# A change to a kernel

A Trainium2 kernel in Tile. Each change is traced through the code before it is run; then its result is given, and at the end why.

## The inputs

The reference program's inputs, by name, type and shape:

~~~text
L0_attn_x: float32 [8, 512, 128]
L0_attn_W_in: float32 [4, 128, 776]
L0_attn_conv_w: float32 [4, 512, 4]
L0_attn_conv_b: float32 [4, 512]
L0_attn_dt_bias: float32 [4, 8]
L0_attn_A_log: float32 [4, 8]
L0_attn_D: float32 [4, 8]
L0_attn_gate_norm_w: float32 [4, 256]
L0_attn_W_out: float32 [4, 256, 128]
L0_attn_block_norm_w: float32 [4, 128]
L0_attn_final_norm_w: float32 [128]
L0_ffn_norm_weight: float32 [128]
L0_ffn_router_w: float32 [8, 128]
L0_ffn_sw1: float32 [128, 512]
L0_ffn_sb1: float32 [512]
L0_ffn_sw2: float32 [512, 128]
L0_ffn_sb2: float32 [128]
L0_ffn_ew1: float32 [8, 128, 512]
L0_ffn_eb1: float32 [8, 512]
L0_ffn_ew2: float32 [8, 512, 128]
L0_ffn_eb2: float32 [8, 128]
L0_c: float32 [8, 128]
L0_wmod: float32 [128, 768]
~~~

## The kernel

This version passes the check below. Parts that the changes do not touch are left out, as marked.

~~~python
from contextlib import ExitStack
import concourse.bass as bass
import concourse.tile as tile
from concourse import mybir
from concourse._compat import with_exitstack
from concourse.masks import make_identity
F32 = mybir.dt.float32
AF = mybir.ActivationFunctionType
ALU = mybir.AluOpType
AX = mybir.AxisListType
PSUM = bass.MemoryType.PSUM
P = 128
# ... lines 13 to 18 stand in the diff
    ctx: ExitStack,
    tc: tile.TileContext,
    x: bass.AP,
    W_in: bass.AP,
    conv_w: bass.AP,
    conv_b: bass.AP,
    dt_bias: bass.AP,
    A_log: bass.AP,
    D: bass.AP,
    gate_w: bass.AP,
    W_out: bass.AP,
    block_w: bass.AP,
    final_w: bass.AP,
    ffn_w: bass.AP,
    router_w: bass.AP,
    sw1: bass.AP,
    sb1: bass.AP,
    sw2: bass.AP,
    sb2: bass.AP,
    ew1: bass.AP,
    eb1: bass.AP,
    ew2: bass.AP,
    eb2: bass.AP,
    c: bass.AP,
    wmod: bass.AP,
    out: bass.AP,
):
    nc = tc.nc
    B, L, DM = x.shape
    NL, _, NPROJ = W_in.shape
    DI = W_out.shape[1]
    NH = D.shape[1]
    E, _, FH = ew1.shape
    NC = L // Q
    NB = DI // P
    NX = NB + 2
    KT = conv_w.shape[2]
    HB = P // HD
# ... lines 57 to 62 stand in the diff
    norm = ctx.enter_context(tc.tile_pool(name="norm", bufs=2))
    cT = const.tile([P, B], F32, name="cT")
    wm = const.tile([P, 6 * DM], F32, name="wm")
    bw = const.tile([P, NL], F32, name="bw")
    gw = const.tile([P, NL, NB], F32, name="gw")
    cw = const.tile([P, NL, NX, KT], F32, name="cw")
    cbias = const.tile([P, NL, NX], F32, name="cbias")
    dtb = const.tile([P, NL, NH], F32, name="dtb")
    negA = const.tile([P, NL, NH], F32, name="negA")
    Dch = const.tile([P, NL, NB], F32, name="Dch")
    fw = const.tile([P, DM], F32, name="fw")
    nw = const.tile([P, 1], F32, name="nw")
    hs = {}
    with nc.allow_non_contiguous_dma(reason="small parameters, laid out once"):
        nc.scalar.dma_start(cT, c.rearrange("b d -> d b"))
        nc.scalar.dma_start(wm, wmod)
        nc.gpsimd.dma_start(bw, block_w.rearrange("l p -> p l"))
        nc.gpsimd.dma_start(cw, conv_w.rearrange("l (k p) t -> p l k t", p=P))
        nc.gpsimd.dma_start(cbias, conv_b.rearrange("l (k p) -> p l k", p=P))
    ident = const.tile([P, P], F32, name="ident")
    make_identity(nc, ident)
    ones = const.tile([P, P], F32, name="ones")
    nc.gpsimd.memset(ones, 1.0)
    upto = const.tile([P, P], F32, name="upto")
# ... lines 87 to 92 stand in the diff
    nc.scalar.activation(sc, cT, AF.Silu)
    scb = const.tile([P, B, P], F32, name="scb")
    nc.vector.tensor_copy(scb, sc.unsqueeze(2).to_broadcast([P, B, P]))
    with nc.allow_non_contiguous_dma(reason="small parameters, laid out once"):
        nc.gpsimd.dma_start(
            dtb.rearrange("p l h -> p (l h)"),
# ... lines 99 to 110 left out
        nc.gpsimd.dma_start(fw, final_w.partition_broadcast(P))
        nc.gpsimd.dma_start(nw, ffn_w.unsqueeze(1))
    def step(gen):
        return gen is not None and next(gen, gen) is not gen
    def finish(gen):
        while step(gen):
            pass
# ... lines 118 to 123 stand in the diff
        rs = small.tile([P, NC], F32, tag="rs", name=f"rs{name}")
        for s in range(NC):
            nc.vector.bn_stats(st[:, s, :], xt[:, s, :])
        for s in range(NC):
            nc.vector.bn_aggr(mv[:, s, :], st[:, s, :])
        yield
        rsqrt(rs, mv[:, :, 1], 1.0, 1e-5)
        yield
        for s in range(NC):
            nc.vector.tensor_scalar(
                ht[:, s, :], xt[:, s, :], mv[:, s, 0:1], rs[:, s : s + 1], ALU.subtract, ALU.mult
            )
        nc.vector.tensor_mul(ht, ht, scale.unsqueeze(1).to_broadcast([P, NC, DM]))
        nc.vector.tensor_add(ht, ht, shift.unsqueeze(1).to_broadcast([P, NC, DM]))
        yield
# ... lines 139 to 147 stand in the diff
        yield
        hn = norm.tile([P, NC, DM], F32, tag="hn", name=f"hn{name}")
        for s in range(NC):
            nc.scalar.activation(hn[:, s, :], ht[:, s, :], AF.Copy, scale=rs[:, s : s + 1])
        for _ in range(rest):
            yield
        pt = bank(f"pt{name}")
        for s in range(NC):
            nc.tensor.transpose(pt[:, s * P : (s + 1) * P], hn[:, s, :], ident)
        hT = pool.tile([P, L], F32, tag="hT", name=f"hT{name}")
# ... lines 158 to 181 stand in the diff
        Wi, Wo, dg = {}, {}, {}
        hT, sz, xbc, px, pz = {}, {}, {}, {}, {}
        vs, us, rr, ww, dts, aa, pcs, cums, edec, dtd, crow, ecum = ({} for _ in range(12))
        dV, Ms, xTs, xds, xes, pg, py, st, gs, sqs, po = ({} for _ in range(11))
        def load_weights(l):
            Wi[l] = wp.tile([P, NPROJ], F32, tag="Wi", name=f"Wi{l}")
            nc.sync.dma_start(Wi[l], W_in[l])
            Wo[l] = wp.tile([P, NB, DM], F32, tag="Wo", name=f"Wo{l}")
            nc.sync.dma_start(Wo[l], W_out[l].rearrange("(k p) m -> p k m", p=P))
        def scale_weights(l):
            dg[l] = wp.tile([P, NB, P], F32, tag="dg", name=f"dg{l}")
            for k in range(NB):
# ... lines 194 to 205 stand in the diff
            hs[b] = ht
            yield from layernorm_mod(xt, md[:, 1, :], md[:, 0, :], ht, f"A{b}")
            yield from rms_transposed(b, 1e-5, bw[:, 0:1], f"A{b}", pbank, htp)
            hT[b] = hTs.pop(b)
        def renorm(u):
            l, b = divmod(u, B)
            yield from rms_transposed(b, 1e-5, bw[:, l + 1 : l + 2], f"_{u}", pbank, htp, NC - 2)
            hT[u + B] = hTs.pop(b)
        def project_x(v, k):
            l = v // B
            px[v, k] = pbank(f"px{v}_{k}")
            c0 = DI + k * P
            nc.tensor.matmul(px[v, k][:, :L], Wi[l][:, c0 : c0 + P], hT[v], start=True, stop=True)
        def project_z(v):
            l = v // B
            for k in range(NB):
                pz[v, k] = pbank(f"pz{v}_{k}")
                nc.tensor.matmul(pz[v, k][:, :L], Wi[l][:, k * P : (k + 1) * P], hT[v], start=True, stop=True)
        def conv_first(v, k):
# ... lines 225 to 227 left out
            nc.scalar.activation(
# ... lines 229 to 231 left out
                bias=cbias[:, l, k : k + 1],
                scale=cw[:, l, k, KT - 1 : KT],
# ... lines 234 to 244 left out
        def silu(v):
            sz[v] = szp.tile([P, NB, L], F32, tag="sz", name=f"sz{v}")
            for k in range(NB):
                nc.scalar.activation(sz[v][:, k, :], pz.pop((v, k))[:, :L], AF.Silu)
            nc.scalar.activation(xbc[v], xbc[v], AF.Silu)
        def project_dt(v):
            l = v // B
            g, bi = divmod(v, GROUP)
            pp = pbank(f"pdt{v}")
            for s in range(NC):
                nc.tensor.matmul(
                    pp[:, s * NH : (s + 1) * NH], hT[v][:, s * P : (s + 1) * P], Wi[l][:, DT0:], start=True, stop=True
                )
            if bi == 0:
                vs[g] = grp.tile([P, GROUP, n], F32, tag="v", name=f"v{g}")
            nc.vector.tensor_add(
                vs[g][:, bi, :].rearrange("p (s h) -> p s h", h=NH),
                pp[:, :n].rearrange("p (s h) -> p s h", h=NH),
# ... lines 263 to 269 stand in the diff
            m = GROUP * n
# ... lines 271 to 278 stand in the diff
            nc.vector.tensor_mul(r, q[:, 1, :], rec)
            nc.vector.tensor_mul(q[:, 2, :], q[:, 1, :], rec)
            nc.vector.scalar_tensor_tensor(w, q[:, 2, :], 0.25, r, ALU.mult, ALU.mult)
        def softplus_c(g):
            m = GROUP * n
            w = ww[g]
            u = pbank(f"spc{g}")[:, :m]
            nc.vector.tensor_scalar(u, w, 1.0 / 15, 1.0 / 13, ALU.mult, ALU.add)
            nc.vector.tensor_mul(u, u, w)
            for k in range(5, 2, -1):
                to = us[g] if k == 3 else u
                nc.vector.scalar_tensor_tensor(to, u, 1.0 / (2 * k + 1), w, ALU.add, ALU.mult)
        def softplus_d(g):
            l = g * GROUP // B
            m = GROUP * n
            r, w, v = rr.pop(g), ww.pop(g), vs.pop(g).rearrange("p g n -> p (g n)")
            u = pbank(f"spd{g}")[:, :m]
# ... lines 296 to 315 left out
        def sums_b(g):
            m = GROUP * n
            pc = pcs.pop(g)
            cums[g] = grp.tile([P, m], F32, tag="cum", name=f"cum{g}")
# ... lines 320 to 335 left out
        def decay_rows(i):
            u, s, g, h0 = where(i)
            dV[i] = df.tile([P, NH, Q], F32, tag="dV", name=f"dV{i}")
# ... lines 339 to 353 left out
        def decay_mask(i):
            nc.gpsimd.affine_select(
                out=dV[i],
                in_=dV[i],
                pattern=[[0, NH], [1, Q]],
                compare_op=ALU.is_ge,
                fill=-200.0,
                base=0,
                channel_multiplier=-1,
# ... lines 363 to 368 left out
        def transposes(i):
# ... lines 370 to 372 left out
            pt = psX.tile([P, 512], F32, tag="x", name=f"ptx{i}")
            for k in range(w // P):
                nc.tensor.transpose(pt[:, k * P : (k + 1) * P], xbc[u][:, k, t], ident)
            xTs[i] = w3.tile([P, DI + P], F32, tag="xT", name=f"xT{i}")
            nc.scalar.copy(xTs[i][:, :w], pt[:, :w])
        def weigh(i):
            u, s, g, h0 = where(i)
            xv = xTs[i][:, :DI].rearrange("p (h d) -> p h d", d=HD)
            xds[i] = w3.tile([P, NH, HD], F32, tag="xd", name=f"xd{i}")
            nc.gpsimd.tensor_mul(xds[i], xv, dts[g][:, h0 : h0 + NH].unsqueeze(2).to_broadcast([P, NH, HD]))
            if s < NC - 1:
                xes[i] = wk.tile([P, NH, HD], F32, tag="xe", name=f"xe{i}")
                nc.gpsimd.tensor_mul(
                    xes[i], xv, dtd[g][:, h0 : h0 + NH].unsqueeze(2).to_broadcast([P, NH, HD])
                )
        def gram(i):
            u, s, g, h0 = where(i)
            t = item_slice(i)
# ... lines 391 to 398 stand in the diff
            py[i] = psY.tile([P, 2 * NB, Q], F32, tag="y", name=f"py{i}")
            if s:
                for k in range(NB):
                    nc.tensor.matmul(
                        py[i][:, k, :],
                        st[i - 1][:, k * P : (k + 1) * P],
                        xbc[u][:, NB + 1, t],
# ... lines 406 to 409 left out
            if s < NC - 1:
                nc.tensor.matmul(
                    py[i][:, NB:, :],
                    xTs[i][:, DI:],
                    xes.pop(i).rearrange("p h d -> p (h d)"),
                    start=(s == 0),
                    stop=True,
                    skip_group_check=True,
                )
            xTs.pop(i)
        def state_decay(i):
# ... lines 421 to 427 stand in the diff
                    st[i - 1].rearrange("p (h d) -> p h d", d=HD),
                    edec[g][:, 1, h0 : h0 + NH].unsqueeze(2).to_broadcast([P, NH, HD]),
                )
        def state_next(i):
            u, s, g, h0 = where(i)
            if s:
                nc.vector.tensor_mul(py[i][:, :NB, :], py[i][:, :NB, :], ecum[u][:, :, s - 1, :])
            if s == NC - 1:
                return
            new = py[i][:, NB:, :].rearrange("p k q -> p (k q)")
            if s == 0:
                nc.scalar.copy(st[i], new)
            else:
                nc.vector.tensor_add(st[i], st[i], new)
        def chunk_out(i):
            u, s, g, h0 = where(i)
            l = u // B
            t = item_slice(i)
            xd, M = xds.pop(i), Ms.pop(i)
            for k in range(NB):
# ... lines 448 to 455 left out
                for j in range(HB):
                    h = k * HB + j
                    nc.tensor.matmul(
                        py[i][j * HD : (j + 1) * HD, k, :],
                        xd[:, h, :],
                        M[:, h, :],
                        start=False,
                        stop=True,
                        skip_group_check=True,
# ... lines 465 to 471 stand in the diff
            nc.scalar.activation(sqs[i], gs[i], AF.Square)
        def project_out(i):
            l = i // NC // B
            g, sq = gs.pop(i), sqs.pop(i)
            pp = psO.tile([P, 512], F32, tag="o", name=f"po{i}")
            for k in range(NB):
                nc.tensor.matmul(pp[:, DM : DM + 1], sq[:, k, :], ones[:, 0:1], start=(k == 0), stop=(k == NB - 1))
            for k in range(NB):
                nc.tensor.matmul(pp[:, :DM], g[:, k, :], Wo[l][:, k, :], start=(k == 0), stop=(k == NB - 1))
            po[i] = pp
        def out_scale(i):
            rs = small.tile([P, 1], F32, tag="rg", name=f"rg{i}")
            nc.vector.tensor_scalar(rs, po[i][:, DM : DM + 1], 1.0 / DI, 1e-5, ALU.mult, ALU.add)
            nc.gpsimd.tensor_tensor(rs, rs, mhalf[:, 0:1], ALU.pow)
            po[i] = po[i], rs
        def out_add(i):
            pp, rs = po.pop(i)
            b, s = i // NC % B, i % NC
            nc.vector.scalar_tensor_tensor(hs[b][:, s, :], pp[:, :DM], rs, hs[b][:, s, :], ALU.mult, ALU.add)
        def item(i):
            return 0 <= i < NI
        def unit(v):
            return 0 <= v < U
        def group_stages(p, stages):
            for stage, late in stages:
                q, r = divmod(p - late, NC)
                if r == 0 and unit(q) and q % GROUP == GROUP - 1:
                    stage(q // GROUP)
        actx.enter_context(tc.manual_schedule())
# ... lines 501 to 506 stand in the diff
            if (p + 2 * NC) % (NC * B) == 0 and unit(p // NC + 2):
                load_weights((p // NC + 2) // B)
            if p % (NC * B) == NC and unit(v):
                scale_weights(v // B)
            if p == NC:
                nc.scalar.activation(negA, negA, AF.Exp)
                nc.scalar.mul(negA, negA, -1.0)
            if (p + EARLY) % NC == 0 and 0 <= (p + EARLY) // NC < B:
                gens[(p + EARLY) // NC] = enter((p + EARLY) // NC)
            if t % NC == 3 and unit(t // NC - 1) and t // NC - 1 + B < U:
                gens[t // NC - 1 + B] = renorm(t // NC - 1)
# ... lines 518 to 553 left out
            if unit(vc):
                conv_tap(vc, jc, 2)
                conv_tap(vc, jc, 3)
                px.pop((vc, jc))
            for key in list(gens):
                if not step(gens[key]):
                    del gens[key]
            if j == 1 and unit(v):
                project_dt(v)
            group_stages(p, ((softplus_a, 2), (softplus_b, 3), (softplus_c, 5), (softplus_d, 6), (sums_b, 7)))
            if unit(v):
                project_x(v, j)
                conv_first(v, j)
            if j == 0 and unit(v - 1):
# ... lines 568 to 726 stand in the diff
    "L0_attn_conv_w",
    "L0_attn_conv_b",
    "L0_attn_dt_bias",
    "L0_attn_A_log",
    "L0_attn_D",
# ... lines 732 to 748 left out
def kernel(**inputs):
# ... lines 750 to 756 left out
    for name in _INS:
        a = _np.ascontiguousarray(inputs[name])
        arrays[f"in_{name}_dram"] = a
        args.append(
            nc.dram_tensor(f"in_{name}_dram", a.shape, _mybir.dt.from_np(a.dtype), kind="ExternalInput").ap()
        )
    shape = inputs["L0_attn_x"].shape
    args.append(nc.dram_tensor("out_0_dram", shape, _mybir.dt.float32, kind="ExternalOutput").ap())
# ... lines 765 to 768 left out
~~~

## The check

Each version is built for the chip and then run in the instruction-level simulator with its race detector on. The run must end, and the outputs must be finite and agree with the reference within bounds. A version can fail by a data race, a semaphore race, a deadlock, NaN or inf, wrong values, a read of memory that it has not written, or a refusal by the build. The simulator fills memory that was never written with NaN and refuses most reads of bytes that still belong to an earlier tile. Tile gives a tile its slot at its first write; tiles of one tag take their slots in the order in which the code first writes them, while other ready work may be reordered; a deadlock over slots is found when the kernel is built. The race detector takes semaphore waits and drains, with what follows from them, as order. Queue order serves between TensorE's matmuls and transposes, except in the row-tile case below; on another engine it does not order a compute instruction's write after an earlier compute instruction's read, whatever the distance. It also counts as data races, when nothing orders them, two engines on one PSUM bank and 32-partition quadrant, reads included; two matmuls from different row tiles of one tiling mode into one bank and quadrant; and two Pool instructions in which different Q7 cores both read or both write the same 16 partitions, the cores being counted from each operand's start partition. A wait on an engine's compute instruction covers its earlier compute instructions. Most reads of SBUF or PSUM bytes last written under another tensor's name are refused, padding included.

## Change 1, to the kernel above

~~~diff
--- before.py
+++ after.py
@@ -13,6 +13,7 @@
 Q = 128
 HD = 32
 GROUP = 2
+TT = 256
 LEAD = 4
 @with_exitstack
 def adaln_mamba_moe(
@@ -57,6 +58,10 @@
     FK = FH // P
     DT0 = NPROJ - NH
     E1 = E + 1
+    T = B * L
+    ER = T
+    NT = (2 * T + E * (TT - 1)) // TT
+    RW = DM + 2
     const = ctx.enter_context(tc.tile_pool(name="const", bufs=1))
     stay = ctx.enter_context(tc.tile_pool(name="stay", bufs=B))
     small = ctx.enter_context(tc.tile_pool(name="small", bufs=4))
@@ -87,6 +92,7 @@
     nc.gpsimd.affine_select(
         out=upto, in_=ones, pattern=[[1, P]], compare_op=ALU.is_ge, fill=0.0, base=0, channel_multiplier=-1
     )
+    unread = const.tile([P, DM], F32, name="unread")
     mhalf = const.tile([P, NC], F32, name="mhalf")
     nc.gpsimd.memset(mhalf, -0.5)
     sc = const.tile([P, B], F32, name="sc")
@@ -118,6 +124,9 @@
     def rsqrt(dst, src, scale, eps):
         nc.gpsimd.tensor_scalar(dst, src, scale, eps, ALU.mult, ALU.add)
         nc.gpsimd.tensor_tensor(dst, dst, mhalf[:, : dst.shape[1]], ALU.pow)
+    def squares(ht, ss):
+        for s in range(NC):
+            nc.scalar.activation(unread, ht[:, s, :], AF.Square, accum_out=ss[:, s : s + 1])
     def layernorm_mod(xt, scale, shift, ht, name):
         st = small.tile([P, NC, 6], F32, tag="st", name=f"st{name}")
         mv = small.tile([P, NC, 2], F32, tag="mv", name=f"mv{name}")
@@ -139,9 +148,7 @@
     def rms_transposed(b, eps, wcol, name, bank, pool, rest=1):
         ht = hs[b]
         ss = small.tile([P, NC], F32, tag="ss", name=f"ss{name}")
-        sq = norm.tile([P, NC, DM], F32, tag="hn", name=f"sqh{name}")
-        for s in range(NC):
-            nc.scalar.activation(sq[:, s, :], ht[:, s, :], AF.Square, accum_out=ss[:, s : s + 1])
+        squares(ht, ss)
         yield
         rs = small.tile([P, NC], F32, tag="rs", name=f"rr{name}")
         rsqrt(rs, ss, 1.0 / DM, eps)
@@ -158,24 +165,194 @@
         nc.scalar.activation(hT, pt[:, :L], AF.Copy, scale=wcol)
         hTs[b] = hT
     hTs = {}
+    fp = ctx.enter_context(tc.tile_pool(name="fp", bufs=1))
+    fx = ctx.enter_context(tc.tile_pool(name="fx", bufs=B))
+    frow = ctx.enter_context(tc.tile_pool(name="frow", bufs=3))
+    f1 = ctx.enter_context(tc.tile_pool(name="f1", bufs=1))
+    f2 = ctx.enter_context(tc.tile_pool(name="f2", bufs=2))
+    lists = ctx.enter_context(tc.tile_pool(name="lists", bufs=1, space=bass.MemoryType.DRAM))
+    rwT = fp.tile([P, E], F32, name="rwT")
+    b1 = fp.tile([P, E1, FK], F32, name="b1")
+    between = fp.tile([1, 1], F32, name="between")
+    b2 = fp.tile([E1, DM], F32, name="b2")
+    w1s = fp.tile([P, FH], F32, name="w1s")
+    w2s = fp.tile([P, FK, DM], F32, name="w2s")
+    rank = fp.tile([P, E], F32, name="rank")
+    below = fp.tile([P, P], F32, name="below")
+    base = fp.tile([P, NC, E], F32, name="base")
+    tok = fp.tile([P, NC], F32, name="tok")
+    blank = fp.tile([P, 2, RW], F32, name="blank")
+    taken = [fp.tile([P, E], F32, name="cum0")]
+    xg = lists.tile([E * ER + TT, RW], F32, name="xg")
+    yg = lists.tile([2 * T + NT * TT, DM], F32, name="yg")
+    def prepare_experts():
+        with nc.allow_non_contiguous_dma(reason="small parameters, laid out once"):
+            nc.sync.dma_start(rwT, router_w.rearrange("e d -> d e"))
+            nc.sync.dma_start(b1[:, :E, :], eb1.rearrange("e (k p) -> p e k", p=P))
+            nc.sync.dma_start(b1[:, E, :], sb1.rearrange("(k p) -> p k", p=P))
+        nc.sync.dma_start(b2[:E, :], eb2)
+        nc.sync.dma_start(b2[E:, :], sb2.unsqueeze(0))
+        nc.sync.dma_start(w1s, sw1)
+        nc.sync.dma_start(w2s, sw2.rearrange("(k p) o -> p k o", p=P))
+        for e in range(E):
+            nc.gpsimd.memset(rank[:, e : e + 1], float(E - e))
+            nc.gpsimd.memset(base[:, :, e], float(e * ER))
+        nc.gpsimd.memset(taken[0], 0.0)
+        nc.gpsimd.memset(blank, 0.0)
+        exact = dict(allow_small_or_imprecise_dtypes=True)
+        yield
+        nc.gpsimd.tensor_sub(below, upto, ident)
+        nc.gpsimd.iota(tok, pattern=[[1, NC]], base=0, channel_multiplier=NC, **exact)
+        nc.gpsimd.iota(blank[:, :, DM + 1], pattern=[[1, 2]], base=2 * T, channel_multiplier=2, **exact)
+        for e in range(E + 1):
+            yield
+            n = ER if e < E else TT
+            nc.sync.dma_start(
+                xg[e * ER : e * ER + n, :].rearrange("(n p s) w -> p n (s w)", p=P, s=2),
+                blank.rearrange("p s w -> p (s w)").unsqueeze(1).to_broadcast([P, n // TT, 2 * RW]),
+            )
+        yield
+    gbs, xs, shared_in, scatters, late = {}, {}, {}, [], {}
+    def rejoin(b):
+        pm = pbank(f"pmF{b}")
+        nc.tensor.matmul(pm[:, : 4 * DM], scb[:, b, :], wm[:, 2 * DM :], start=True, stop=True)
+        pv = pm[:, : 4 * DM].rearrange("p (k d) -> p k d", d=DM)
+        gates = pv[:, 0:4:3, :]
+        yield
+        h = hs[b]
+        md = norm.tile([P, 2, DM], F32, tag="md", name=f"mdF{b}")
+        mag = f1.tile([P, 2, DM], F32, tag="mag", name=f"mag{b}")
+        sgn = f1.tile([P, 2, DM], F32, tag="sgn", name=f"sgn{b}")
+        nc.scalar.activation(mag, gates, AF.Abs)
+        nc.scalar.copy(md[:, 0, :], pv[:, 1, :])
+        nc.scalar.activation(md[:, 1, :], pv[:, 2, :], AF.Copy, bias=1.0)
+        ss = small.tile([P, NC], F32, tag="ss", name=f"ssF{b}")
+        squares(h, ss)
+        yield
+        nc.vector.tensor_scalar(sgn, gates, 0.0, 2.0, ALU.is_ge, ALU.mult)
+        nc.vector.tensor_scalar_max(mag, mag, 0.25)
+        gb = fx.tile([P, DM], F32, tag="gb", name=f"gb{b}")
+        gbs[b] = gb
+        ga = f1.tile([P, DM], F32, tag="ga", name=f"ga{b}")
+        nc.vector.scalar_tensor_tensor(ga, sgn[:, 0, :], -1.0, mag[:, 0, :], ALU.add, ALU.mult)
+        nc.vector.scalar_tensor_tensor(gb, sgn[:, 1, :], -1.0, mag[:, 1, :], ALU.add, ALU.mult)
+        nc.vector.tensor_mul(ga, ga, fw)
+        rs = small.tile([P, NC], F32, tag="rs", name=f"rrF{b}")
+        rsqrt(rs, ss, 1.0 / DM, 1e-5)
+        yield
+        for s in range(NC):
+            nc.vector.scalar_tensor_tensor(h[:, s, :], h[:, s, :], rs[:, s : s + 1], ga, ALU.mult, ALU.mult)
+        nc.vector.tensor_add(xs[b], xs[b], h)
+        yield from layernorm_mod(xs[b], md[:, 1, :], md[:, 0, :], h, f"F{b}")
+        ss = small.tile([P, NC], F32, tag="ss", name=f"ssG{b}")
+        squares(h, ss)
+        yield
+        rs = small.tile([P, NC], F32, tag="rs", name=f"rrG{b}")
+        rsqrt(rs, ss, 1.0 / DM, 1e-8)
+        yield
+        while scatters and scatters[0][0] <= b - 3:
+            scatter(*scatters.pop(0)[1:])
+        rows = [frow.tile([P, NC, RW], F32, tag=f"row{c}", name=f"row{c}_{b}") for c in range(2)]
+        for s in range(NC):
+            nc.scalar.activation(rows[0][:, s, :DM], h[:, s, :], AF.Copy, scale=rs[:, s : s + 1])
+        yield
+        pt = pbank(f"ptF{b}")
+        for s in range(NC):
+            nc.tensor.transpose(pt[:, s * P : (s + 1) * P], rows[0][:, s, :DM], ident)
+        nc.vector.tensor_copy(rows[1][:, :, :DM], rows[0][:, :, :DM])
+        yield
+        hT = h.rearrange("p s d -> p (s d)")
+        nc.scalar.activation(hT, pt[:, :L], AF.Copy, scale=nw)
+        yield
+        pr = pbank(f"pr{b}")
+        for s in range(NC):
+            nc.tensor.matmul(pr[:, s * E : (s + 1) * E], hT[:, s * P : (s + 1) * P], rwT, start=True, stop=True)
+        yield
+        def t3(tag):
+            return f2.tile([P, NC, E], F32, tag=tag, name=f"{tag}{b}")
+        def t2(tag):
+            return f2.tile([P, NC], F32, tag=tag, name=f"{tag}{b}")
+        def wide(col):
+            return col.unsqueeze(2).to_broadcast([P, NC, E])
+        p = t3("prob")
+        nc.scalar.activation(p.rearrange("p s e -> p (s e)"), pr[:, : NC * E], AF.Exp, scale=-1.0)
+        yield
+        rk = rank.unsqueeze(1).to_broadcast([P, NC, E])
+        nc.vector.tensor_scalar_add(p, p, 1.0)
+        nc.vector.reciprocal(p, p)
+        def first_largest(src, n):
+            m, r, oh = t2(f"m{n}"), t2(f"r{n}"), t3(f"oh{n}")
+            nc.vector.tensor_reduce(m, src, AX.X, ALU.max)
+            nc.vector.tensor_tensor(oh, src, wide(m), ALU.is_equal)
+            nc.vector.tensor_mul(oh, oh, rk)
+            nc.vector.tensor_reduce(r, oh, AX.X, ALU.max)
+            nc.vector.tensor_tensor(oh, oh, wide(r), ALU.is_equal)
+            return m, oh
+        m1, oh1 = first_largest(p, 1)
+        rest = t3("rest")
+        nc.vector.scalar_tensor_tensor(rest, oh1, -2.0, p, ALU.mult, ALU.add)
+        m2, oh2 = first_largest(rest, 2)
+        mx, before = t3("mx"), t3("before")
+        nc.vector.tensor_add(mx, oh1, oh2)
+        nc.vector.tensor_copy(before[:, 0, :], taken[b])
+        for s in range(1, NC):
+            nc.vector.tensor_add(before[:, s, :], before[:, s - 1, :], mx[:, s - 1, :])
+        taken.append(fp.tile([P, E], F32, name=f"cum{b + 1}"))
+        nc.vector.tensor_add(taken[b + 1], before[:, NC - 1, :], mx[:, NC - 1, :])
+        yield
+        den = t2("den")
+        nc.vector.scalar_tensor_tensor(den, m1, 1e-6, m2, ALU.add, ALU.add)
+        nc.vector.reciprocal(den, den)
+        cm = fx.tile([P, NC, E1], F32, tag="cm", name=f"cm{b}")
+        nc.vector.memset(cm[:, :, E:], 1.0)
+        nc.vector.tensor_mul(p, mx, p)
+        nc.vector.tensor_mul(cm[:, :, :E], p, wide(den))
+        for c, m in enumerate((m1, m2)):
+            nc.vector.tensor_mul(rows[c][:, :, DM], m, den)
+            nc.vector.tensor_scalar_add(rows[c][:, :, DM + 1], tok, float(c * T + b * L))
+        pp = pbank(f"pos{b}")
+        n = NC * E
+        nc.tensor.matmul(pp[:, :n], below, mx.rearrange("p s e -> p (s e)"), start=True, stop=False)
+        nc.tensor.matmul(pp[:, :n], ones, before.rearrange("p s e -> p (s e)"), start=False, stop=True)
+        yield
+        pos = t3("pos")
+        nc.vector.tensor_add(pos, pp[:, :n].rearrange("p (s e) -> p s e", e=E), base)
+        for c, oh in enumerate((oh1, oh2)):
+            at = t2(f"at{c}")
+            nc.vector.tensor_mul(oh, oh, pos)
+            nc.vector.tensor_reduce(at, oh, AX.X, ALU.add)
+            ix = frow.tile([P, NC], mybir.dt.uint32, tag=f"ix{c}", name=f"ix{c}_{b}")
+            nc.vector.tensor_copy(ix, at)
+            for s in range(NC):
+                scatters.append((b, xg, rows[c][:, s, :], ix[:, s : s + 1], "rows"))
+        shared_in[b] = hT, cm
+        yield
+    def scatter(to, of, ix, group):
+        nc.gpsimd.memset(between, 0.0)
+        i = nc.gpsimd.indirect_dma_start(
+            out=to, out_offset=bass.IndirectOffsetOnAxis(ap=ix, axis=0), in_=of, in_offset=None
+        )
+        tc.declare_no_dep(i.ins, group=group, reason="the rows that they write are distinct")
+        tc.add_to_no_dep_group(group, i.ins)
+    front = ctx.enter_context(ExitStack())
+    psP = front.enter_context(tc.tile_pool(name="psP", bufs=3, space=PSUM))
+    def pbank(name):
+        return psP.tile([P, 512], F32, tag="p", name=name)
     with ExitStack() as actx:
         wp = actx.enter_context(tc.tile_pool(name="wp", bufs=2))
-        xin = actx.enter_context(tc.tile_pool(name="xin", bufs=4))
         htp = actx.enter_context(tc.tile_pool(name="htp", bufs=4))
-        szp = actx.enter_context(tc.tile_pool(name="szp", bufs=5))
-        xbp = actx.enter_context(tc.tile_pool(name="xbp", bufs=6))
+        szp = actx.enter_context(tc.tile_pool(name="szp", bufs=4))
+        xbp = actx.enter_context(tc.tile_pool(name="xbp", bufs=5))
         grp = actx.enter_context(tc.tile_pool(name="grp", bufs=3))
+        one = actx.enter_context(tc.tile_pool(name="one", bufs=1))
         wk = actx.enter_context(tc.tile_pool(name="wk", bufs=2))
         w3 = actx.enter_context(tc.tile_pool(name="w3", bufs=3))
         df = actx.enter_context(tc.tile_pool(name="df", bufs=6))
         rows = actx.enter_context(tc.tile_pool(name="rows", bufs=3, space=bass.MemoryType.DRAM))
-        psP = actx.enter_context(tc.tile_pool(name="psP", bufs=3, space=PSUM))
         psX = actx.enter_context(tc.tile_pool(name="psX", bufs=1, space=PSUM))
         psG = actx.enter_context(tc.tile_pool(name="psG", bufs=1, space=PSUM))
         psY = actx.enter_context(tc.tile_pool(name="psY", bufs=2, space=PSUM))
         psO = actx.enter_context(tc.tile_pool(name="psO", bufs=1, space=PSUM))
-        def pbank(name):
-            return psP.tile([P, 512], F32, tag="p", name=name)
         U = NL * B
         NI = U * NC
         n = NC * NH
@@ -194,12 +371,12 @@
                 nc.gpsimd.tensor_scalar_mul(Wo[l][:, k, :], Wo[l][:, k, :], gw[:, l, k : k + 1])
                 nc.gpsimd.tensor_scalar_mul(dg[l][:, k, :], ident, Dch[:, l, k : k + 1])
         def enter(b):
-            xt = xin.tile([P, NC, DM], F32, tag="x", name=f"x{b}")
+            xs[b] = xt = fx.tile([P, NC, DM], F32, tag="x", name=f"x{b}")
             nc.sync.dma_start(xt, x[b].rearrange("(s p) d -> p s d", p=P))
             yield
             pm = pbank(f"pmA{b}")
             nc.tensor.matmul(pm[:, : 2 * DM], scb[:, b, :], wm[:, : 2 * DM], start=True, stop=True)
-            md = xin.tile([P, 2, DM], F32, tag="md", name=f"mdA{b}")
+            md = norm.tile([P, 2, DM], F32, tag="md", name=f"mdA{b}")
             nc.scalar.copy(md[:, 0, :], pm[:, :DM])
             nc.scalar.activation(md[:, 1, :], pm[:, DM : 2 * DM], AF.Copy, bias=1.0)
             ht = stay.tile([P, NC, DM], F32, tag="h", name=f"h{b}")
@@ -263,7 +440,7 @@
                 dtb[:, l, :].unsqueeze(1).to_broadcast([P, NC, NH]),
             )
         def softplus_a(g):
-            us[g] = u = grp.tile([P, GROUP * n], F32, tag="u", name=f"u{g}")
+            us[g] = u = one.tile([P, GROUP * n], F32, tag="u", name=f"u{g}")
             nc.scalar.activation(u, vs[g].rearrange("p g n -> p (g n)"), AF.Abs)
             nc.scalar.activation(u, u, AF.Exp, scale=-1.0)
         def softplus_b(g):
@@ -271,8 +448,8 @@
             u = us[g]
             q = pbank(f"spb{g}").rearrange("p (k m) -> p k m", m=m)
             rec = wk.tile([P, m], F32, tag="rec", name=f"rec{g}")
-            rr[g] = r = grp.tile([P, m], F32, tag="r", name=f"r{g}")
-            ww[g] = w = grp.tile([P, m], F32, tag="w", name=f"w{g}")
+            rr[g] = r = one.tile([P, m], F32, tag="r", name=f"r{g}")
+            ww[g] = w = one.tile([P, m], F32, tag="w", name=f"w{g}")
             nc.vector.tensor_scalar_add(q[:, 0, :], u, 2.0)
             nc.vector.reciprocal(rec, q[:, 0, :])
             nc.vector.tensor_scalar_mul(q[:, 1, :], u, 2.0)
@@ -391,8 +568,8 @@
             pg[i] = psG.tile([P, Q], F32, tag="g", name=f"pg{i}")
             nc.tensor.matmul(pg[i], xbc[u][:, NB, t], xbc[u][:, NB + 1, t], start=True, stop=True)
         def mix(i):
-            Ms[i] = wk.tile([P, NH, Q], F32, tag="M", name=f"M{i}")
-            nc.vector.tensor_mul(Ms[i], dV.pop(i), pg.pop(i).unsqueeze(1).to_broadcast([P, NH, Q]))
+            Ms[i] = dV.pop(i)
+            nc.vector.tensor_mul(Ms[i], Ms[i], pg.pop(i).unsqueeze(1).to_broadcast([P, NH, Q]))
         def state_out(i):
             u, s, g, h0 = where(i)
             t = item_slice(i)
@@ -421,7 +598,7 @@
             u, s, g, h0 = where(i)
             if s == NC - 1:
                 return
-            st[i] = w3.tile([P, DI], F32, tag="st", name=f"st{i}")
+            st[i] = wk.tile([P, DI], F32, tag="st", name=f"st{i}")
             if s:
                 nc.gpsimd.tensor_mul(
                     st[i].rearrange("p (h d) -> p h d", d=HD),
@@ -465,7 +642,7 @@
                     )
         def gate(i):
             u, s, g, h0 = where(i)
-            gs[i] = w3.tile([P, NB, Q], F32, tag="g", name=f"g{i}")
+            gs[i] = wk.tile([P, NB, Q], F32, tag="g", name=f"g{i}")
             nc.vector.tensor_mul(gs[i], py.pop(i)[:, :NB, :], sz[u][:, :, item_slice(i)])
         def square(i):
             sqs[i] = wk.tile([P, NB, Q], F32, tag="sq", name=f"sq{i}")
@@ -501,6 +678,13 @@
         gens = {}
         EARLY = 8
         for t in range(-NC * LEAD - EARLY, NI + 4):
+            if t == NC:
+                gens["experts"] = prepare_experts()
+            b, s = divmod(t - NC * (U - B) - NC - 2, NC)
+            if s == 0 and 0 <= b < B:
+                gens[U + b] = rejoin(b)
+            if scatters:
+                scatter(*scatters.pop(0)[1:])
             p = t + NC * LEAD
             v, j = divmod(p, NC)
             vc, jc = divmod(p - 1, NC)
@@ -568,159 +752,183 @@
                 project_z(v - 1)
             if item(t + 4):
                 decay_rows(t + 4)
-    fp = ctx.enter_context(tc.tile_pool(name="fp", bufs=1))
-    f2 = ctx.enter_context(tc.tile_pool(name="f2", bufs=2))
-    fx = ctx.enter_context(tc.tile_pool(name="fx", bufs=3))
-    psA = ctx.enter_context(tc.tile_pool(name="psA", bufs=4, space=PSUM))
-    psD = ctx.enter_context(tc.tile_pool(name="psD", bufs=2, space=PSUM))
+    fc = ctx.enter_context(tc.tile_pool(name="fc", bufs=1))
+    fh = ctx.enter_context(tc.tile_pool(name="fh", bufs=2))
+    fw3 = ctx.enter_context(tc.tile_pool(name="fw3", bufs=4))
+    psS = front.enter_context(tc.tile_pool(name="psS", bufs=2, space=PSUM))
+    def shared(b):
+        hT, cm = shared_in.pop(b)
+        pc = pbank(f"pcm{b}")
+        for s in range(NC):
+            nc.tensor.matmul(pc[:E1, s * P : (s + 1) * P], cm[:, s, :], ident, start=True, stop=True)
+        cmT = fh.tile([E1, L], F32, tag="cmT", name=f"cmT{b}")
+        nc.scalar.copy(cmT, pc[:E1, :L])
+        hd = fh.tile([P, FK, L], F32, tag="hds", name=f"hds{b}")
+        for k in range(FK):
+            ph = pbank(f"phs{b}_{k}")
+            nc.tensor.matmul(ph[:, :L], w1s[:, k * P : (k + 1) * P], hT, start=True, stop=True)
+            if k % 2:
+                nc.vector.tensor_scalar(hd[:, k, :], ph[:, :L], b1[:, E, k : k + 1], 0.0, ALU.add, ALU.max)
+            else:
+                nc.scalar.activation(hd[:, k, :], ph[:, :L], AF.Relu, bias=b1[:, E, k : k + 1])
+            yield
+        pe = psS.tile([P, NC, DM], F32, tag="d", name=f"pes{b}")
+        for s in range(NC):
+            t = slice(s * P, (s + 1) * P)
+            nc.tensor.matmul(pe[:, s, :], cmT[:, t], b2, start=True, stop=False)
+            for k in range(FK):
+                nc.tensor.matmul(pe[:, s, :], hd[:, k, t], w2s[:, k, :], start=False, stop=(k == FK - 1))
+            yield
+        acc = fh.tile([P, NC, DM], F32, tag="acc", name=f"acc{b}")
+        nc.vector.tensor_mul(acc, pe, gbs[b].unsqueeze(1).to_broadcast([P, NC, DM]))
+        nc.gpsimd.tensor_add(xs[b], xs[b], acc)
+    exact = dict(allow_small_or_imprecise_dtypes=True)
+    ahead = fc.tile([P, E, ER // TT], F32, name="ahead")
+    nc.gpsimd.iota(ahead, pattern=[[0, E], [TT, ER // TT]], base=0, channel_multiplier=0, **exact)
+    tiles = fc.tile([P, NT, E], F32, name="tiles")
+    nc.gpsimd.iota(tiles, pattern=[[1, NT], [0, E]], base=0, channel_multiplier=0, **exact)
+    tab = {}
+    def tables():
+        pn = pbank("pn")
+        nc.tensor.matmul(pn[:, :E], ones, taken[B], start=True, stop=True)
+        yield
+        full = fc.tile([P, E, ER // TT], F32, name="full")
+        nc.vector.tensor_tensor(
+            full, pn[:, :E].unsqueeze(2).to_broadcast([P, E, ER // TT]), ahead, ALU.is_gt
+        )
+        c = fc.tile([P, E], F32, name="c")
+        nc.vector.tensor_reduce(c, full, AX.X, ALU.add)
+        ends = fc.tile([P, E], F32, name="ends")
+        nc.vector.tensor_copy(ends, c)
+        for e in range(1, E):
+            nc.vector.tensor_add(ends[:, e : e + 1], ends[:, e - 1 : e], c[:, e : e + 1])
+        starts = fc.tile([P, E], F32, name="starts")
+        nc.vector.tensor_sub(starts, ends, c)
+        def wide(v):
+            return v.unsqueeze(1).to_broadcast([P, NT, E])
+        mine, past = (fc.tile([P, NT, E], F32, name=n) for n in ("mine", "past"))
+        nc.vector.tensor_tensor(past, tiles, wide(ends), ALU.is_ge)
+        nc.vector.tensor_tensor(mine, tiles, wide(starts), ALU.is_ge)
+        nc.vector.tensor_sub(mine, mine, past)
+        at, ex, row = (fc.tile([P, NT], F32, name=n) for n in ("at", "ex", "row"))
+        nc.vector.tensor_reduce(ex, past, AX.X, ALU.add)
+        nc.vector.tensor_tensor(past, tiles, wide(starts), ALU.subtract)
+        nc.vector.tensor_mul(past, past, mine)
+        nc.vector.tensor_reduce(at, past, AX.X, ALU.add)
+        nc.vector.tensor_scalar_mul(row, ex, float(ER))
+        nc.vector.scalar_tensor_tensor(row, at, float(TT), row, ALU.mult, ALU.add)
+        nc.vector.tensor_scalar_min(ex, ex, float(E - 1))
+        tab["to"] = to = fc.tile([P, 2, NT], mybir.dt.int32, name="to")
+        nc.vector.tensor_copy(to[:1, 0, :], ex[:1])
+        nc.vector.tensor_copy(to[:1, 1, :], row[:1])
+        yield
+        tab["b1"] = bs = fc.tile([P, NT, FK], F32, name="bs")
+        for k in range(FK):
+            nc.vector.tensor_mul(past, mine, wide(b1[:, :E, k]))
+            nc.vector.tensor_reduce(bs[:, :, k], past, AX.X, ALU.add)
+            yield
     def bank(name):
         return psA.tile([P, 512], F32, tag="a", name=name)
-    rwT = fp.tile([P, E], F32, name="rwT")
-    w1 = fp.tile([P, E1, FH], F32, name="w1")
-    b1 = fp.tile([P, E1, FK], F32, name="b1")
-    w2 = fp.tile([P, E1, FK, DM], F32, name="w2")
-    b2 = fp.tile([E1, DM], F32, name="b2")
-    with nc.allow_non_contiguous_dma(reason="small parameters, laid out once"):
-        nc.sync.dma_start(rwT, router_w.rearrange("e d -> d e"))
-        nc.sync.dma_start(b1[:, :E, :], eb1.rearrange("e (k p) -> p e k", p=P))
-        nc.sync.dma_start(b1[:, E, :], sb1.rearrange("(k p) -> p k", p=P))
-    nc.sync.dma_start(b2[:E, :], eb2)
-    nc.sync.dma_start(b2[E:, :], sb2.unsqueeze(0))
-    nc.sync.dma_start(w1[:, E, :], sw1)
-    nc.sync.dma_start(w2[:, E, :, :], sw2.rearrange("(k p) o -> p k o", p=P))
-    for e in range(E):
-        nc.sync.dma_start(w1[:, e, :], ew1[e])
-        nc.sync.dma_start(w2[:, e, :, :], ew2[e].rearrange("(k p) o -> p k o", p=P))
-    rank = fp.tile([P, E], F32, name="rank")
-    for e in range(E):
-        nc.gpsimd.memset(rank[:, e : e + 1], float(E - e))
-    gbs, xs = {}, {}
-    def rejoin(b):
-        xs[b] = fx.tile([P, NC, DM], F32, tag="x", name=f"xF{b}")
-        nc.sync.dma_start(xs[b], x[b].rearrange("(s p) d -> p s d", p=P))
-        pm = bank(f"pmF{b}")
-        nc.tensor.matmul(pm[:, : 4 * DM], scb[:, b, :], wm[:, 2 * DM :], start=True, stop=True)
-        pv = pm[:, : 4 * DM].rearrange("p (k d) -> p k d", d=DM)
-        gates = pv[:, 0:4:3, :]
-        sgn = f2.tile([P, 2, DM], F32, tag="sgn", name=f"sgn{b}")
-        nc.vector.tensor_scalar(sgn, gates, 0.0, 2.0, ALU.is_ge, ALU.mult)
-        mag = f2.tile([P, 2, DM], F32, tag="mag", name=f"mag{b}")
-        nc.scalar.activation(mag, gates, AF.Abs)
-        nc.vector.tensor_scalar_max(mag, mag, 0.25)
-        gb = f2.tile([P, DM], F32, tag="gb", name=f"gb{b}")
-        gbs[b] = gb
-        ga = f2.tile([P, DM], F32, tag="ga", name=f"ga{b}")
-        nc.vector.scalar_tensor_tensor(ga, sgn[:, 0, :], -1.0, mag[:, 0, :], ALU.add, ALU.mult)
-        nc.vector.scalar_tensor_tensor(gb, sgn[:, 1, :], -1.0, mag[:, 1, :], ALU.add, ALU.mult)
-        nc.vector.tensor_mul(ga, ga, fw)
-        md = norm.tile([P, 2, DM], F32, tag="md", name=f"mdF{b}")
-        nc.scalar.copy(md[:, 0, :], pv[:, 1, :])
-        nc.vector.tensor_scalar_add(md[:, 1, :], pv[:, 2, :], 1.0)
-        sq = norm.tile([P, NC, DM], F32, tag="hn", name=f"sqF{b}")
-        nc.scalar.activation(sq, hs[b], AF.Square)
-        ss = small.tile([P, NC], F32, tag="ss", name=f"ssF{b}")
-        nc.vector.tensor_reduce(ss, sq, AX.X, ALU.add)
-        rs = small.tile([P, NC], F32, tag="rs", name=f"rrF{b}")
-        rsqrt(rs, ss, 1.0 / DM, 1e-5)
-        yield
-        for s in range(NC):
-            nc.vector.scalar_tensor_tensor(
-                hs[b][:, s, :], hs[b][:, s, :], rs[:, s : s + 1], ga, ALU.mult, ALU.mult
-            )
-        nc.vector.tensor_add(xs[b], xs[b], hs[b])
-        yield from layernorm_mod(xs[b], md[:, 1, :], md[:, 0, :], hs[b], f"F{b}")
-        yield from rms_transposed(b, 1e-8, nw, f"F{b}", bank, fx)
-        yield
-        yield from route(b)
-    def route(b):
-        pr = bank(f"pr{b}")
-        for s in range(NC):
-            nc.tensor.matmul(
-                pr[:, s * E : (s + 1) * E], hTs[b][:, s * P : (s + 1) * P], rwT, start=True, stop=True
-            )
-        def t3(tag):
-            return f2.tile([P, NC, E], F32, tag=tag, name=f"{tag}{b}")
-        def t2(tag):
-            return f2.tile([P, NC], F32, tag=tag, name=f"{tag}{b}")
-        def wide(col):
-            return col.unsqueeze(2).to_broadcast([P, NC, E])
-        rk = rank.unsqueeze(1).to_broadcast([P, NC, E])
-        p = t3("prob")
-        nc.scalar.activation(p.rearrange("p s e -> p (s e)"), pr[:, : NC * E], AF.Exp, scale=-1.0)
-        yield
-        nc.vector.tensor_scalar_add(p, p, 1.0)
-        nc.vector.reciprocal(p, p)
-        def first_largest(src, n):
-            m, r, oh = t2(f"m{n}"), t2(f"r{n}"), t3(f"oh{n}")
-            nc.vector.tensor_reduce(m, src, AX.X, ALU.max)
-            nc.vector.tensor_tensor(oh, src, wide(m), ALU.is_equal)
-            nc.vector.tensor_mul(oh, oh, rk)
-            nc.vector.tensor_reduce(r, oh, AX.X, ALU.max)
-            nc.vector.tensor_tensor(oh, oh, wide(r), ALU.is_equal)
-            return m, oh
-        m1, oh1 = first_largest(p, 1)
-        rest = t3("rest")
-        nc.vector.scalar_tensor_tensor(rest, oh1, -2.0, p, ALU.mult, ALU.add)
-        m2, oh2 = first_largest(rest, 2)
-        den = t2("den")
-        nc.vector.scalar_tensor_tensor(den, m1, 1e-6, m2, ALU.add, ALU.add)
-        nc.vector.reciprocal(den, den)
-        cm = f2.tile([P, NC, E1], F32, tag="cm", name=f"cm{b}")
-        nc.gpsimd.memset(cm[:, :, E:], 1.0)
-        nc.vector.tensor_add(oh1, oh1, oh2)
-        nc.vector.tensor_mul(oh1, oh1, p)
-        nc.vector.tensor_mul(cm[:, :, :E], oh1, wide(den))
-        yield
-        pc = bank(f"pcm{b}")
-        for s in range(NC):
-            nc.tensor.matmul(pc[:E1, s * P : (s + 1) * P], cm[:, s, :], ident, start=True, stop=True)
-        cmT = f2.tile([E1, L], F32, tag="cmT", name=f"cmT{b}")
-        nc.scalar.copy(cmT, pc[:E1, :L])
-        routes[b] = cm, cmT
-    routes = {}
-    finish(rejoin(0))
-    for b in range(B):
-        cm, cmT = routes.pop(b)
-        acc = f2.tile([P, NC, DM], F32, tag="acc", name=f"acc{b}")
-        def hidden(e):
-            hd = f2.tile([P, FK, L], F32, tag="hd", name=f"hd{b}_{e}")
+    xts, w1x, w2x, rows_in, hds = {}, {}, {}, {}, {}
+    def fetch(j):
+        to = tab["to"]
+        e = nc.sync.value_load(to[:1, 0, j : j + 1], min_val=0, max_val=E - 1)
+        r = nc.sync.value_load(to[:1, 1, j : j + 1], min_val=0, max_val=E * ER)
+        w1x[j] = fw3.tile([P, FH], F32, tag="w1", name=f"w1_{j}")
+        nc.sync.dma_start(w1x[j], ew1[bass.ds(e, 1)].rearrange("o d h -> d (o h)"))
+        rows_in[j] = fw3.tile([P, 2, RW], F32, tag="rows", name=f"rows{j}")
+        nc.sync.dma_start(rows_in[j], xg[bass.ds(r, TT), :].rearrange("(p s) w -> p s w", s=2))
+        w2x[j] = fw3.tile([P, FK, DM], F32, tag="w2", name=f"w2_{j}")
+        nc.sync.dma_start(w2x[j], ew2[bass.ds(e, 1)].rearrange("o (k p) d -> p (o k) d", p=P))
+    def turn(j):
+        pt = psT.tile([P, 2, P], F32, tag="t", name=f"pt{j}")
+        for s in range(2):
+            nc.tensor.transpose(pt[:, s, :], rows_in[j][:, s, :DM], ident)
+        xts[j] = fh.tile([P, TT], F32, tag="xt", name=f"xt{j}")
+        nc.scalar.activation(xts[j], pt.rearrange("p s t -> p (s t)"), AF.Copy, scale=nw)
+    def hidden(j):
+        hds[j] = hd = fh.tile([P, FK, TT], F32, tag="hd", name=f"hd{j}")
+        xt, w1 = xts.pop(j), w1x.pop(j)
+        for half in range(2):
+            ph = bank(f"ph{j}_{half}").rearrange("p (k t) -> p k t", t=TT)
+            ks = range(half * FK // 2, (half + 1) * FK // 2)
+            for i, k in enumerate(ks):
+                nc.tensor.matmul(ph[:, i, :], w1[:, k * P : (k + 1) * P], xt, start=True, stop=True)
+            for i, k in enumerate(ks):
+                bias = tab["b1"][:, j, k : k + 1]
+                if half:
+                    nc.vector.tensor_scalar(hd[:, k, :], ph[:, i, :], bias, 0.0, ALU.add, ALU.max)
+                else:
+                    nc.scalar.activation(hd[:, k, :], ph[:, i, :], AF.Relu, bias=bias)
+    def combine(j):
+        hd, w2, rows = hds.pop(j), w2x.pop(j), rows_in.pop(j)
+        pe = psD.tile([P, 2, DM], F32, tag="d", name=f"pe{j}")
+        for s in range(2):
             for k in range(FK):
-                ph = bank(f"ph{b}_{e}_{k}")
-                nc.tensor.matmul(ph[:, :L], w1[:, e, k * P : (k + 1) * P], hTs[b], start=True, stop=True)
-                if k % 2:
-                    nc.vector.tensor_scalar(hd[:, k, :], ph[:, :L], b1[:, e, k : k + 1], 0.0, ALU.add, ALU.max)
-                else:
-                    nc.scalar.activation(hd[:, k, :], ph[:, :L], AF.Relu, bias=b1[:, e, k : k + 1])
-            return hd
-        def combine(e, hd):
-            pe = psD.tile([P, NC, DM], F32, tag="d", name=f"pe{b}_{e}")
-            for s in range(NC):
-                t = slice(s * P, (s + 1) * P)
-                if e == E:
-                    nc.tensor.matmul(pe[:, s, :], cmT[:, t], b2, start=True, stop=False)
-                for k in range(FK):
-                    nc.tensor.matmul(
-                        pe[:, s, :], hd[:, k, t], w2[:, e, k, :], start=(k == 0 and e < E), stop=(k == FK - 1)
-                    )
-            if e == E:
-                nc.scalar.copy(acc, pe)
-            else:
-                for s in range(NC):
-                    nc.vector.scalar_tensor_tensor(
-                        acc[:, s, :], pe[:, s, :], cm[:, s, e : e + 1], acc[:, s, :], ALU.mult, ALU.add
-                    )
-        coming = rejoin(b + 1) if b + 1 < B else None
-        order = [E, *range(E)]
-        hd = hidden(order[0])
-        for i, e in enumerate(order):
-            nxt = hidden(order[i + 1]) if i + 1 < len(order) else None
-            combine(e, hd)
-            hd = nxt
-            step(coming)
-        finish(coming)
-        nc.vector.tensor_mul(acc, acc, gbs[b].unsqueeze(1).to_broadcast([P, NC, DM]))
-        nc.vector.tensor_add(acc, acc, xs[b])
-        nc.sync.dma_start(out[b].rearrange("(s p) d -> p s d", p=P), acc)
+                nc.tensor.matmul(
+                    pe[:, s, :], hd[:, k, s * P : (s + 1) * P], w2[:, k, :], start=(k == 0), stop=(k == FK - 1)
+                )
+        ix = fh.tile([P, 2], mybir.dt.uint32, tag="ix", name=f"ix_{j}")
+        own = fh.tile([P, 2], F32, tag="own", name=f"own{j}")
+        nc.vector.tensor_scalar(own, rows[:, :, DM + 1], float(2 * T), float(j * TT), ALU.is_ge, ALU.mult)
+        nc.vector.tensor_add(ix, own, rows[:, :, DM + 1])
+        y = fh.tile([P, 2, DM], F32, tag="y", name=f"y{j}")
+        for s in range(2):
+            nc.vector.tensor_scalar_mul(y[:, s, :], pe[:, s, :], rows[:, s, DM : DM + 1])
+        for s in range(2):
+            scatter(yg, y[:, s, :], ix[:, s : s + 1], "results")
+    with tc.manual_schedule():
+        first = None
+        tail = [iter(rejoin_left) for rejoin_left in gens.values()]
+        making = None
+        b = 0
+        while True:
+            for g in list(tail):
+                if not step(g):
+                    tail.remove(g)
+            for _ in range(2):
+                if scatters:
+                    scatter(*scatters.pop(0)[1:])
+            if making is None and b < B and b in shared_in:
+                making = shared(b)
+                b += 1
+            if making is not None and not step(making):
+                making = None
+            if not tail and not tab:
+                tab["steps"] = tables()
+            if "steps" in tab and not step(tab["steps"]):
+                tab["steps"] = None
+            if not tail and making is None and b == B and not scatters and tab.get("steps", 0) is None:
+                break
+        front.close()
+        psT = ctx.enter_context(tc.tile_pool(name="psT", bufs=2, space=PSUM))
+        psA = ctx.enter_context(tc.tile_pool(name="psA", bufs=4, space=PSUM))
+        psD = ctx.enter_context(tc.tile_pool(name="psD", bufs=2, space=PSUM))
+        for j in range(3):
+            fetch(j)
+        turn(0)
+        turn(1)
+        hidden(0)
+        for j in range(NT):
+            if j + 3 < NT:
+                fetch(j + 3)
+            if j + 1 < NT:
+                hidden(j + 1)
+            if j + 2 < NT:
+                turn(j + 2)
+            combine(j)
+        for b in range(B):
+            ys = []
+            for c in range(2):
+                y = fw3.tile([P, NC, DM], F32, tag=f"y{c}", name=f"y{c}_{b}")
+                r = c * T + b * L
+                eng = nc.sync if c else nc.scalar
+                eng.dma_start(y, yg[r : r + L, :].rearrange("(p s) d -> p s d", s=NC))
+                ys.append(y)
+            nc.vector.tensor_add(ys[0], ys[0], ys[1])
+            nc.vector.tensor_mul(ys[0], ys[0], gbs[b].unsqueeze(1).to_broadcast([P, NC, DM]))
+            nc.vector.tensor_add(xs[b], xs[b], ys[0])
+            nc.sync.dma_start(out[b].rearrange("(s p) d -> p s d", p=P), xs[b])
 _INS = [
     "L0_attn_x",
     "L0_attn_W_in",
~~~

### Trace

1. Hunks in order.
 - Constants TT, T, ER, NT, RW; new `unread`; `squares` replaces a `hn` scratch.
 - Pools fp, fx and f2 opened ahead of the main loop; new pools frow, f1 and DRAM `lists` (xg, yg); `prepare_experts`; `rejoin` with routing and row scatters; `scatter`; psP moved to `front`.
 - xin removed (x to fx, md to norm); szp 5→4, xbp 6→5; u, r, w to one buffer; M takes dV's tile; st and g go from w3 to wk.
 - The main loop starts the experts' and rejoin generators and pops scatters.
 - Dense experts become shared(b), tables, fetch/turn/hidden/combine and a final gather.

2. Sizes. `pm[:, :4*DM]` in a 512-column bank gives DM≤128, and x has DM=128. `t % NC == 3` needs NC≥4, and `pt[:, :L]` gives L≤512, so NC=4. renorm(u) starts at t=4u+7 and transposes at its sixth step, t=4u+12. Its consumer is at t=4(u+B-4), so B=4 or 5 comes too early. B=8 fits and is used below as a working value: T=4096.

3. Routing positions. `upto` is 1 for column≥row, and subtracting ident leaves column>row. As lhsT, `below` therefore sums partitions k<i. `ones` times `before` adds all earlier columns and batches, because before[s]=before[s-1]+mx[s-1] starts at taken[b]. Each token of an expert gets a distinct position. `base` adds e*ER, and a count cannot exceed T=ER. Indices inside one scatter are therefore unique, as the Trainium skill's DMA page requires of an indirect scatter.

4. Token labels. Is `tok` = 4p+s at odds with x, laid out as `(s p)`? The label only names a yg row. The gather reads `"(p s) d -> p s d", s=NC`, so tile position [p,s] receives row 4p+s, and out is stored as `(s p)` like x. The pair is consistent.

5. Blank rows. `"(n p s) w -> p n (s w)"` with s=2 fills 256-row blocks from blank, for e=0..E, the last with n=TT. All E*ER+TT rows are written. The index is 2T+2p+s with weight 0. In combine, `own` adds j*256, so the largest yg row is 2T+255+(NT-1)*256 = 2T+NT*TT-1, in bounds. The gather reads rows below 2T, each written once per choice. Is anything unwritten read? No: c=0 and c=1 each cover every label.

6. Tile table. The count of i with total>256i is the ceiling. NT=floor((2T+255E)/256) bounds the sum. A surplus tile has mine=0, ex=E and at=0, so row=E*ER, the final blank block. ex is clipped to E-1 and its bias row is zero. A middle tile gives ex*ER+at*256. r+TT never exceeds E*ER+TT. This closes for values and bounds.

7. Values. Rows hold h*rs without nw, and turn applies `scale=nw`. The shared hT has nw already. Expert biases eb2 arrive through cmT times b2, whose last row is sb2 with cm=1. y is scaled by m*den, then by gb. rank, the two maxima and den are as before. The overwrite of h by hT follows the rows[0] reads and the transposes of rows[0], all seen by Tile.

8. Banks of psP in issue order: three. rejoin starts at t%4==2. Segment 1 holds pm through segment 3, which runs at j=0 in the gens loop, before `project_z`. At j=3, before px is popped, the live banks can be pm, px and the sums bank: three. At j=3 rejoin(0) allocates pt at its tenth segment, while rejoin(2)'s pm may be live and softplus_b's bank can be the third. px follows. softplus_b falls at j=3, as the sums do, but for the other group parity, so it never meets the sums bank.

9. Does `pp`, allocated at segment 15 and read at 16, meet project_z? Segment 15 is at t0+14, j=0. For b=0, p=4(U-8)+22+14=4(U+1), so v-1=U and `unit(v-1)` is false. The two z banks are gone. pr is live from j=1 to j=2, beside at most the bank of `softplus_c`. No fourth live bank appears among the printed lines; lines 518 to 553 are left out.

10. PSUM totals: front 3, psX 1, psG 1, psY 2, psO 1 = 8. Later 3+2, then after `front.close()` 2+4+2 = 8. Generators left in `tail` call pbank from psP, which is still open, and use norm, small, f1, f2, frow and fx, none of them in actx.

11. SBUF slots. rejoin(b) issues scatters of b-3 before writing row tiles, so frow's three slots free in order. mdF is live for segments 2 to 6 and successors start four steps apart, so two slots hold. fetch(j+3) before combine(j) has j..j+3 live: four of four. hd has j and j+1: two of two. xt has at most two.

12. Shrunken pools. u, r and w of group g end at late 6, and the next group's first write is at 8+2, so one slot holds. xbc[v+5] is written at t=4v+4, after the item stages of that step; item 4v+3 must finish by then. dV[i+6] is written at t=i+2 and needs chunk_out(i) by then. sz and gs ask the same of gate and project_out. Their offsets stand in lines left out, so only a residual risk remains. The SBUF total cannot be formed either.

13. Does rejoin read hs too early? It starts at last item+3, and its first segment leaves h alone. squares comes at last item+4, the step at which renorm also reads h. The loop ends at NI+3, so the last rejoin has that step as well.

14. Engine legality. No Pool instruction takes PSUM: acc is made by VectorE before `nc.gpsimd.tensor_add(xs[b], xs[b], acc)`. Each VectorE instruction has at most one PSUM tensor among its inputs, such as pe, pn, pp, ph, pg or gates. Halves of hidden use separate banks for ACT and DVE. Pool operands start at partition 0, and partition 8 of b2 is reached by DMA. DMA casts are absent, and both indirect DMAs issue from gpsimd. `unread` is written by ScalarE alone.

15. Scatters. The no-dep groups drop edges only among members; rows within a group are distinct, by steps 3 and 5. Blank fills and later reads are not members, so their order stays with Tile. How the group treats a later reader is builder behaviour on which the Trainium skill does not say. Names such as `cum1` appear in both fp and grp; they are different pools and tiles, and nothing printed shows a clash.

16. Forecast: no fault follows from the printed lines. The riskiest new access is the dynamic read `xg[bass.ds(r, TT), :]`, closed by the fills for every e up to E and by row=E*ER for surplus tiles. Residual risks are a slot deadlock in the shrunken pools, then the no-dep groups.

Verdict before the run: it passes the check (chance of passing: 70 in 100).

### Result

The version passed the check. It also gave the right result on a Trainium2 chip.

## Why change 1 passed

A near version deadlocked:

~~~text
DeadlockException: Deadlock detected!
Tile po122_9933 (needed by I-9934, InstMatmult from kernel.py::655) is waiting for a slot of tag 'o' of pool 'psO' (bufs=1); all of that tag's slots are held by po121_9830.
Tile row1_3_9790 (needed by I-9884, InstTensorCopy from kernel.py::262) is waiting for a slot of tag 'row1' of pool 'frow' (bufs=3); all of that tag's slots are held by row1_0_8763, row1_1_9079, row1_2_9442.
If the tiles on a line above must be live at the same time, raise bufs= for their tag or give some of them another tag.
  line 971, in kernel: with _tile.TileContext(nc) as tc:
~~~

From that version to this one:

~~~diff
--- before.py
+++ after.py
@@ -185,5 +185,5 @@
     taken = [fp.tile([P, E], F32, name="cum0")]
     xg = lists.tile([E * ER + TT, RW], F32, name="xg")
-    yg = lists.tile([2 * T + TT, DM], F32, name="yg")
+    yg = lists.tile([2 * T + NT * TT, DM], F32, name="yg")
     def prepare_experts():
         with nc.allow_non_contiguous_dma(reason="small parameters, laid out once"):
@@ -251,6 +251,6 @@
         rsqrt(rs, ss, 1.0 / DM, 1e-8)
         yield
-        while len(scatters) > 2 * NC * 2:
-            scatter(*scatters.pop(0))
+        while scatters and scatters[0][0] <= b - 3:
+            scatter(*scatters.pop(0)[1:])
         rows = [frow.tile([P, NC, RW], F32, tag=f"row{c}", name=f"row{c}_{b}") for c in range(2)]
         for s in range(NC):
@@ -325,5 +325,5 @@
             nc.vector.tensor_copy(ix, at)
             for s in range(NC):
-                scatters.append((xg, rows[c][:, s, :], ix[:, s : s + 1], "rows"))
+                scatters.append((b, xg, rows[c][:, s, :], ix[:, s : s + 1], "rows"))
         shared_in[b] = hT, cm
         yield
@@ -685,5 +685,5 @@
                 gens[U + b] = rejoin(b)
             if scatters:
-                scatter(*scatters.pop(0))
+                scatter(*scatters.pop(0)[1:])
             p = t + NC * LEAD
             v, j = divmod(p, NC)
@@ -870,5 +870,7 @@
                 )
         ix = fh.tile([P, 2], mybir.dt.uint32, tag="ix", name=f"ix_{j}")
-        nc.vector.tensor_copy(ix, rows[:, :, DM + 1])
+        own = fh.tile([P, 2], F32, tag="own", name=f"own{j}")
+        nc.vector.tensor_scalar(own, rows[:, :, DM + 1], float(2 * T), float(j * TT), ALU.is_ge, ALU.mult)
+        nc.vector.tensor_add(ix, own, rows[:, :, DM + 1])
         y = fh.tile([P, 2, DM], F32, tag="y", name=f"y{j}")
         for s in range(2):
@@ -887,5 +889,5 @@
             for _ in range(2):
                 if scatters:
-                    scatter(*scatters.pop(0))
+                    scatter(*scatters.pop(0)[1:])
             if making is None and b < B and b in shared_in:
                 making = shared(b)
~~~

The tightest place is the `row0`/`row1` tags of `frow`, with `bufs=3`. A batch's row tiles stay live at least until its scatters have been issued. `row0` is first written in the ninth segment of `rejoin(b)` and `row1` in the tenth. Its eight scatters (with NC=4) are appended in the sixteenth, and the main loop pops one per step.

Let `rejoin(0)` start at step t0. Its scatters are appended at t0+15. `rejoin(3)` starts at t0+12, reaches the flush and the first write of `row0` at t0+20, and copies into `row1` at t0+21. By then batches 0 and 1 have appended 16, and the pops at t0+16 to t0+20 took 5, so 11 remain. The first 3 are batch 0's, all for `rows[1]`.

The near version's `while len(scatters) > 2 * NC * 2` tests for more than 16, so it issues none of them. One more pop at t0+21 leaves 2 of the 3 queued. The copy into `row1_3` then waits for `row1_0`, whose readers come later in the code. The message names that pair, and names `row1` but not `row0`, as the count gives. `po122` waiting on `po121` is likely a consequence: its VectorE reader stands behind the blocked copy.

This version tags each entry with its batch, and `while scatters and scatters[0][0] <= b - 3` issues exactly those 3 first. The rule, three slots held at least until the last reader is issued, comes from the code and the message.

The trace in hindsight. Step 2 miscounts: with `rest` = NC-2 = 2, renorm(u) transposes at its fifth step, t=4u+11, not at its sixth; that B=4 or 5 comes too early still holds. Step 11 decided it: "rejoin(b) issues scatters of b-3 before writing row tiles" names the change that removes this deadlock, though the step did not count the queue. The larger `yg` and `own`, which also differ, give the blank rows of each tile their own targets and do not bear on the slots. The pass settles the slot doubts of step 12, the SBUF total left unformed there, and the bank count of step 9; steps 8, 9 and 12 rested partly on left-out lines, and step 2's B=8 was a working guess. The correct chip result bears out the no-dep groups of step 15 for this run's inputs only; other routings are not run.

To carry over. When a change queues the readers of rotating tiles for later issue, count by hand how many are still queued when the code first writes the tile that reuses the oldest slot. Check that the flush is tied to that tile's age, since a threshold on queue length can leave its last readers behind.
